# Attention and quantised-FFN kernel: placing the residual buffer at the top of SBUF, and issuing the final pass's hidden-state loads in groups of four steps with four semaphores

A Trainium2 kernel in raw Bass, reviewed for correctness before it was run.

## The reference

~~~python
import numpy as np
import jax
import jax.numpy as jnp
def _softmax(x, axis=-1):
    return jax.nn.softmax(x, axis=axis)
def _gelu(x):
    return jax.nn.gelu(x, approximate=True)
def _silu(x):
    return jax.nn.silu(x)
def _sigmoid(x):
    return jax.nn.sigmoid(x)
def _layernorm(x, axis=-1, eps=1e-05):
    m = jnp.mean(x, axis=axis, keepdims=True)
    v = jnp.var(x, axis=axis, keepdims=True)
    return (x - m) / jnp.sqrt(v + eps)
def _scatter_add(tgt, idx, src, axis=0):
    return tgt.at[idx].add(src)
def _segment_sum(src, seg, n):
    return jax.ops.segment_sum(src, seg, n)
kernel_name = 'mk_flamingo_gated_d1_seqx_r2_41d4cf'
def setup_inputs(seed: int=0):
    np.random.seed(seed)
    _w = jnp.asarray
    def _rec_inputs():
        import jax
        import jax.numpy as jnp
        _rk = jax.random.key(seed)
        x = -0.0002928 + 1 * jax.random.normal(jax.random.fold_in(_rk, 1), (4, 2048, 512), jnp.float32)
        _lenS = 2048 - jax.random.randint(jax.random.fold_in(_rk, 7), (4,), 0, max(1, 2048 // 4) + 1, jnp.int32)
        _lenS2 = 77 - jax.random.randint(jax.random.fold_in(_rk, 8), (4,), 0, max(1, 77 // 4) + 1, jnp.int32)
        _ctx_1024P = jax.random.normal(jax.random.fold_in(_rk, 11), (4, 16, 512), jnp.float32)
        _ctx_1024c = jax.random.dirichlet(jax.random.fold_in(_rk, 511), 0.3 * jnp.ones((16,), jnp.float32), (4, 77))
        _ctx_1024t = jnp.einsum('bsk,bkd->bsd', _ctx_1024c, _ctx_1024P)
        _ctx_1024t = _ctx_1024t * jax.lax.rsqrt(jnp.mean(jnp.square(_ctx_1024t)) + 1e-12) * 0.953939
        ctx_1024 = -1.39393e-06 + 0.999914 * (_ctx_1024t + 0.3 * jax.random.normal(jax.random.fold_in(_rk, 611), (4, 77, 512), jnp.float32))
        _validS = jnp.arange(2048)[None, :] < _lenS[:, None]
        _validS2 = jnp.arange(77)[None, :] < _lenS2[:, None]
        _causal = jnp.tril(jnp.ones((2048, 2048), dtype=bool))
        mask_1x1xSxS2_ik0 = jnp.where(jnp.broadcast_to(_validS2[0:1, None, None, :], (1, 1, 2048, 77)), 0, 1).astype(jnp.int32)
        _g = jax.random.normal(jax.random.fold_in(_rk, 9001), (2, 1), jnp.float32)
        _g = jnp.sign(_g) * jnp.maximum(jnp.abs(_g), 1.0) + (_g == 0) * 1.0
        g_xattn = _g[0]
        g_ffn = _g[1]
        return (x, ctx_1024, mask_1x1xSxS2_ik0, g_xattn, g_ffn)
    x, ctx_1024, mask_1x1xSxS2_ik0, g_xattn, g_ffn = _rec_inputs()
    def _L0_xattn_setup():
        import jax, jax.numpy as jnp
        import numpy as np
        import math
        B, S, D, H = (2, 1024, 512, 16)
        DK = D // H
        def _split_heads(x):
            b, s, _ = x.shape
            return x.reshape(b, s, H, DK).transpose(0, 2, 1, 3)
        key = jax.random.key(seed)
        ks = jax.random.split(key, 12)
        std = 1.0 / math.sqrt(D)
        inp = {'q': jax.random.normal(ks[0], (B, S, D), jnp.float32), 'k': jax.random.normal(ks[1], (B, S, D), jnp.float32), 'v': jax.random.normal(ks[2], (B, S, D), jnp.float32), 'mask': jnp.tril(jnp.ones((S, S), jnp.int32))[None, None, :, :], 'wq': jax.random.normal(ks[3], (D, D), jnp.float32) * std, 'bq': jax.random.normal(ks[4], (D,), jnp.float32) * std, 'wk': jax.random.normal(ks[5], (D, D), jnp.float32) * std, 'bk': jax.random.normal(ks[6], (D,), jnp.float32) * std, 'wv': jax.random.normal(ks[7], (D, D), jnp.float32) * std, 'bv': jax.random.normal(ks[8], (D,), jnp.float32) * std, 'wo': jax.random.normal(ks[9], (D, D), jnp.float32) * std, 'bo': jax.random.normal(ks[10], (D,), jnp.float32) * std}
        return inp
    _L0_xattn_all = _L0_xattn_setup()
    _L0_xattn_in = {k: v for k, v in _L0_xattn_all.items() if k in ('wq', 'bq', 'wk', 'bk', 'wv', 'bv', 'wo', 'bo')}
    del _L0_xattn_all
    def _L0_ffn_setup():
        import jax, jax.numpy as jnp
        import numpy as np
        QMAX = 127.0
        def _ste_round(v):
            return v + jax.lax.stop_gradient(jnp.round(v) - v)
        def _act_fake_quant(x, clip_factor):
            scale = jax.nn.sigmoid(clip_factor) * jnp.max(jnp.abs(x)) / QMAX
            return jnp.clip(_ste_round(x / scale), -QMAX - 1.0, QMAX) * scale
        def _weight_fake_quant(w):
            scale = jnp.max(jnp.abs(w), axis=1, keepdims=True) / QMAX
            return jnp.clip(_ste_round(w / scale), -QMAX - 1.0, QMAX) * scale
        key = jax.random.key(seed)
        k1, k2, k3, k4 = jax.random.split(key, 4)
        B, S, H, I = (8, 4096, 512, 1408)
        return {'x': jax.random.normal(k1, (B, S, H), dtype=jnp.float32), 'clip_x': jnp.full((1,), 4.0, dtype=jnp.float32), 'clip_down': jnp.full((1,), 4.0, dtype=jnp.float32), 'w_gate': jax.random.normal(k2, (I, H), dtype=jnp.float32) * 0.02, 'w_up': jax.random.normal(k3, (I, H), dtype=jnp.float32) * 0.02, 'w_down': jax.random.normal(k4, (H, I), dtype=jnp.float32) * 0.02}
    _L0_ffn_all = _L0_ffn_setup()
    _L0_ffn_in = {k: v for k, v in _L0_ffn_all.items() if k in ('clip_x', 'clip_down', 'w_gate', 'w_up', 'w_down')}
    del _L0_ffn_all
    return {'x': x, 'ctx_1024': ctx_1024, 'mask_1x1xSxS2_ik0': mask_1x1xSxS2_ik0, 'g_xattn': g_xattn, 'g_ffn': g_ffn, 'L0_xattn_wq': _L0_xattn_in['wq'], 'L0_xattn_bq': _L0_xattn_in['bq'], 'L0_xattn_wk': _L0_xattn_in['wk'], 'L0_xattn_bk': _L0_xattn_in['bk'], 'L0_xattn_wv': _L0_xattn_in['wv'], 'L0_xattn_bv': _L0_xattn_in['bv'], 'L0_xattn_wo': _L0_xattn_in['wo'], 'L0_xattn_bo': _L0_xattn_in['bo'], 'L0_ffn_clip_x': _L0_ffn_in['clip_x'], 'L0_ffn_clip_down': _L0_ffn_in['clip_down'], 'L0_ffn_w_gate': _L0_ffn_in['w_gate'], 'L0_ffn_w_up': _L0_ffn_in['w_up'], 'L0_ffn_w_down': _L0_ffn_in['w_down']}
def reference(x, ctx_1024, mask_1x1xSxS2_ik0, g_xattn, g_ffn, L0_xattn_wq, L0_xattn_bq, L0_xattn_wk, L0_xattn_bk, L0_xattn_wv, L0_xattn_bv, L0_xattn_wo, L0_xattn_bo, L0_ffn_clip_x, L0_ffn_clip_down, L0_ffn_w_gate, L0_ffn_w_up, L0_ffn_w_down):
    import jax
    import jax.numpy as jnp
    def _L0_xattn_ref(q, k, v, mask, wq, bq, wk, bk, wv, bv, wo, bo):
        import jax, jax.numpy as jnp
        import numpy as np
        import math
        B, S, D, H = (2, 1024, 512, 16)
        DK = D // H
        def _split_heads(x):
            b, s, _ = x.shape
            return x.reshape(b, s, H, DK).transpose(0, 2, 1, 3)
        query = _split_heads(q @ wq.T + bq)
        key_h = _split_heads(k @ wk.T + bk)
        value = _split_heads(v @ wv.T + bv)
        scale = 1.0 / math.sqrt(DK)
        scores = jnp.einsum('bhqd,bhkd->bhqk', query, key_h) * scale
        scores = jnp.where(mask == 0, jnp.float32(-1000000000.0), scores)
        attn = jax.nn.softmax(scores, axis=-1)
        x = jnp.einsum('bhqk,bhkd->bhqd', attn, value)
        x = x.transpose(0, 2, 1, 3).reshape(q.shape[0], -1, H * DK)
        return x @ wo.T + bo
    def _L0_ffn_ref(x, clip_x, clip_down, w_gate, w_up, w_down):
        import jax, jax.numpy as jnp
        import numpy as np
        QMAX = 127.0
        def _ste_round(v):
            return v + jax.lax.stop_gradient(jnp.round(v) - v)
        def _act_fake_quant(x, clip_factor):
            scale = jax.nn.sigmoid(clip_factor) * jnp.max(jnp.abs(x)) / QMAX
            return jnp.clip(_ste_round(x / scale), -QMAX - 1.0, QMAX) * scale
        def _weight_fake_quant(w):
            scale = jnp.max(jnp.abs(w), axis=1, keepdims=True) / QMAX
            return jnp.clip(_ste_round(w / scale), -QMAX - 1.0, QMAX) * scale
        xq = _act_fake_quant(x, clip_x[0])
        gate = jnp.einsum('bsh,ih->bsi', xq, _weight_fake_quant(w_gate))
        up = jnp.einsum('bsh,ih->bsi', xq, _weight_fake_quant(w_up))
        h = _act_fake_quant(jax.nn.silu(gate) * up, clip_down[0])
        return jnp.einsum('bsi,hi->bsh', h, _weight_fake_quant(w_down))
    x = x + jnp.tanh(g_xattn[0]) * _L0_xattn_ref(_layernorm(x, axis=-1), ctx_1024, ctx_1024, mask_1x1xSxS2_ik0, L0_xattn_wq, L0_xattn_bq, L0_xattn_wk, L0_xattn_bk, L0_xattn_wv, L0_xattn_bv, L0_xattn_wo, L0_xattn_bo)
    x = x + jnp.tanh(g_ffn[0]) * _L0_ffn_ref(_layernorm(x, axis=-1), L0_ffn_clip_x, L0_ffn_clip_down, L0_ffn_w_gate, L0_ffn_w_up, L0_ffn_w_down)
    return x
_drawn_inputs = setup_inputs
def setup_inputs(seed=0):
    import zlib
    import numpy as np
    out = dict(_drawn_inputs(seed))
    spreads = {}
    factors = {'L0_xattn_bq': 5.485, 'L0_xattn_bk': 8.0}
    for name, (base, spread) in spreads.items():
        noise = np.random.default_rng([zlib.crc32(name.encode()), seed]).standard_normal(out[name].shape)
        drawn = base * np.exp(spread * noise) if base else spread * noise
        out[name] = jnp.asarray(drawn.astype(out[name].dtype))
    for name, factor in factors.items():
        out[name] = (out[name] * factor).astype(out[name].dtype)
    return out
~~~

## The kernel before

This version passed the check below.

Parts that the change does not touch are left out, as marked.

~~~python
from contextlib import ExitStack
import numpy as np
import concourse.bass as bass
from concourse import mybir
from concourse.alu_op_type import AluOpType as ALU
f32 = mybir.dt.float32
f32r = mybir.dt.float32r
bf16 = mybir.dt.bfloat16
i8 = mybir.dt.int8
i32 = mybir.dt.int32
ACT = mybir.ActivationFunctionType
AX = mybir.AxisListType
B, S, D = 4, 2048, 512
KEYS = 77
H, DK = 16, 32
I = 1408
P = 128
TOK = 4 * P
CH = B * S // TOK
CB = S // TOK
DB = D // P
IB = I // P
HG = P // DK
G = H // HG
GK = HG * KEYS
HK = H * KEYS
ROWS = -(-GK // 3)
CUTS = [(r * ROWS, min(ROWS, GK - r * ROWS)) for r in range(3)]
NT = 3 * G
VP = -(-ROWS // 16) * 16
EPS = 1e-5
QMAX = 127.0
MASKED = -float(2 ** 60)
STEP = 256
STEPS = B * S // STEP
def wait(eng, sem, value):
    if not (isinstance(value, int) and value <= 0):
        eng.wait_ge(sem, value)
def wait_apart(eng, met_sem, met_value, sem, value):
    eng.wait_ge(met_sem, met_value)
    eng.wait_ge(sem, value)
def at_index(ap, axis, index):
    where = [slice(None)] * len(ap.shape)
    where[axis] = index if isinstance(index, int) else bass.ds(index, 1)
    got = ap[tuple(where)]
    return got if isinstance(index, int) else got.squeeze(axis)
def build(nc, x, ctx, mask, g_xattn, g_ffn, wq, bq, wk, bk, wv, bv, wo, bo, clip_x, clip_down,
          w_gate, w_up, w_down, out):
    stack = ExitStack()
    with stack:
        def sem(name):
            return stack.enter_context(nc.semaphore(name))
        size = {f32: 4, f32r: 4, i32: 4, bf16: 2, i8: 1}
        base = -(-nc.sbuf_base // 64) * 64
        def place(at, *tensors):
            made = []
            for name, shape, dt in tensors:
                made.append(nc.alloc_sbuf_tensor_at(name, shape, dt, offset=at))
                at += -(-int(np.prod(shape[1:])) * size[dt] // 32) * 32
            return [*made, at]
        (ident, identb, bq_sb, gates, wsc, sd, stat2, rstd2, gm, gmr, scl, hmax,
         newt, ve2, wam, small_end) = place(
            base,
            ("ident", [P, P], f32), ("identb", [P, P], bf16),
            ("bq_sb", [P, DB], f32),
            ("gates", [P, 4], f32),
            ("wsc", [P, 2, IB], f32),
            ("sd", [P, DB], f32),
            ("stat2", [P, 3, CH * 4], f32),
            ("rstd2", [P, CH * 4], f32),
            ("gm", [P, 2], f32), ("gmr", [P, 2], f32), ("scl", [P, 8], f32),
            ("hmax", [P, CH, 6], f32),
            ("newt", [P, 2, CH * 4], f32), ("ve2", [P, CH * 4], f32),
            ("wam", [P, 3, 2], f32))
        w_at = small_end
        W_T, Wd_T, w_end = place(w_at, ("W_T", [P, 2, DB, I], bf16), ("Wd_T", [P, IB, D], bf16))
        (raw, wi8, wbf, WqT_hi, WqT_lo, WoT_hi, WoT_lo, Kbd, Vbd, at) = place(
            w_end,
            ("raw", [P, I], f32), ("wi8", [P, I], i8), ("wbf", [P, I], bf16),
            ("WqT_hi", [P, DB, D], f32r), ("WqT_lo", [P, DB, D], f32r),
            ("WoT_hi", [P, DB, D], f32r), ("WoT_lo", [P, DB, D], f32r),
            ("Kbd", [P, 2, G, GK], f32r),
            ("Vbd", [VP, NT, P], f32))
        xnT_at = at
        xnT_hi, xnT_lo, at = place(at, ("xnT_hi", [P, DB, TOK], f32r), ("xnT_lo", [P, DB, TOK], f32r))
        oT_hi, oT_lo, _ = place(xnT_at, ("oT_hi", [P, DB, TOK], f32r), ("oT_lo", [P, DB, TOK], f32r))
        qT_at = at
        qT_hi, qT_lo, at = place(at, ("qT_hi", [P, DB, TOK], f32r), ("qT_lo", [P, DB, TOK], f32r))
        PT_at = at
        PT, at = place(at, ("PT", [ROWS, NT, TOK], f32))
        Pr_at = at
        Pr, at = place(at, ("Pr", [P, 4, HK], f32))
        xn_at = at
        (xn, xs, maskb, bo_sb, dscr, st1, mv1, ve1, y1, t1, r1, st2, mv2, mx, rs, ri, at) = place(
            at, ("xn", [P, 4, D], f32), ("xs", [P, 3, 4, D], f32), ("maskb", [P, S // P, KEYS], bf16),
            ("bo_sb", [P, D], f32), ("dscr", [P, D], f32),
            ("st1", [P, 4, 6], f32), ("mv1", [P, 4, 2], f32), ("ve1", [P, 4], f32), ("y1", [P, 4], f32),
            ("t1", [P, 4], f32), ("r1", [P, 4], f32), ("st2", [P, 4, 6], f32), ("mv2", [P, 3, 4], f32),
            ("mx", [P, 2, 8], f32), ("rs", [P, 2, H], f32), ("ri", [P, 2, H], f32))
        Kimg, _ = place(w_at, ("Kimg", [P, B, 2, G, GK], f32r))
        swk, swv, swq, _ = place(PT_at, ("swk", [P, DB, D], f32), ("swv", [P, DB, D], f32),
                                 ("swq", [P, DB, D], f32))
        Vimg, _ = place(PT_at, ("Vimg", [VP, B, NT, P], f32))
        swo, sctx, bk_sb, _ = place(Pr_at, ("swo", [P, DB, D], f32), ("sctx", [KEYS, B, D], f32),
                                    ("bk_sb", [P, DB], f32))
        WkT, WvT, _ = place(qT_at, ("WkT", [P, DB, D], f32), ("WvT", [P, DB, D], f32))
        ctxT, v_sb, bv_sb, _ = place(xnT_at, ("ctxT", [P, DB, B * KEYS], f32),
                                     ("v_sb", [KEYS, B, D], f32), ("bv_sb", [KEYS, D], f32))
        mask_i, _ = place(xn_at, ("mask_i", [P, S // P, KEYS], i32))
        xq_i8, xq, xqT, sil, hs, x2, at1 = place(
            w_end, ("xq_i8", [P, 4, D], i8), ("xq", [P, 4, D], bf16), ("xqT", [P, 2, DB, TOK], bf16),
            ("sil", [P, 2, TOK], f32), ("hs", [P, IB, TOK], f32), ("x2", [P, CH * 4, D], f32))
        hl, hi8, _ = place(w_end, ("hl", [P, 3, IB, STEP], f32), ("hi8", [P, 2, IB, STEP], i8))
        hq, y, sdrow, ones, _ = place(w_at, ("hq", [P, 2, IB, STEP], bf16), ("y", [P, 2, 2, D], f32),
                                      ("sdrow", [P, D], f32), ("ones", [P, P], f32))
        sdiag, _ = place(w_at + 2 * 2 * IB * STEP, ("sdiag", [P, D], f32))
        work = stack.enter_context(nc.psum_tensor("work", [P, 4, 512], f32))
        score = stack.enter_context(nc.psum_tensor("score", [P, 4, 512], f32))
        kimg_dram = nc.dram_tensor("kimg_dram", [P, B, 2 * G * GK], f32, kind="Internal").ap()
        vimg_dram = nc.dram_tensor("vimg_dram", [VP, B, NT * P], f32, kind="Internal").ap()
        x2_dram = nc.dram_tensor("x2_dram", [CH, P, 4, D], f32, kind="Internal").ap()
        h_dram = nc.dram_tensor("h_dram", [STEPS, P, IB, STEP], f32, kind="Internal").ap()
        x_in = x.rearrange("b s d -> (b s) d").rearrange("(c p j) d -> c p j d", p=P, j=4)
        x_out = out.rearrange("b s d -> (b s) d").rearrange("(c p j) d -> c p j d", p=P, j=4)
        wk_in, wv_in, wq_in, wo_in, ctx_in = map(sem, ("wk_in", "wv_in", "wq_in", "wo_in", "ctx_in"))
        small_in, mask_in, const_made, zero_made = map(sem, ("small_in", "mask_in", "const_made", "zero_made"))
        set_mm, set_hi, set_ev, gates_made = map(sem, ("set_mm", "set_hi", "set_ev", "gates_made"))
        kimg_out, vpiece, vimg_out, maskb_made, vzero = map(
            sem, ("kimg_out", "vpiece", "vimg_out", "maskb_made", "vzero"))
        x_loaded, k_loaded, v_loaded, x2_stored = map(sem, ("x_loaded", "k_loaded", "v_loaded", "x2_stored"))
        ln1_bn0, ln1_bn, ln1_step, ln1_log, ln1_pow, xn_made = map(
            sem, ("ln1_bn0", "ln1_bn", "ln1_step", "ln1_log", "ln1_pow", "xn_made"))
        xt_mm, xt_hi, xt_lo = map(sem, ("xt_mm", "xt_hi", "xt_lo"))
        q_mm, q_hi, q_lo = map(sem, ("q_mm", "q_hi", "q_lo"))
        s_mm, s_max, s_sub, exp_made, sum_made, ri_made, p_made = map(
            sem, ("s_mm", "s_max", "s_sub", "exp_made", "sum_made", "ri_made", "p_made"))
        pt_mm, pt_ev, o_mm, o_hi, o_lo = map(sem, ("pt_mm", "pt_ev", "o_mm", "o_hi", "o_lo"))
        y_mm, x_biased, x2_made = map(sem, ("y_mm", "x_biased", "x2_made"))
        ln2_bn, ln2_agg, ln2_dev, ln2_max, ln2_kept = map(
            sem, ("ln2_bn", "ln2_agg", "ln2_dev", "ln2_max", "ln2_kept"))
        raw_in, w_step, w_read, w_int, w_mm, w_ev = map(
            sem, ("raw_in", "w_step", "w_read", "w_int", "w_mm", "w_ev"))
        b1_step, b1_log, b1_pow, b1_red, xq_scaled = map(
            sem, ("b1_step", "b1_log", "b1_pow", "b1_red", "xq_scaled"))
        x2_in, xq_step, xq_made, xqt_mm, xqt_ev = map(
            sem, ("x2_in", "xq_step", "xq_made", "xqt_mm", "xqt_ev"))
        gu_mm, sil_made, h_made, h_max, f_end = map(sem, ("gu_mm", "sil_made", "h_made", "h_max", "f_end"))
        h_stored = [sem(f"h_stored{n}") for n in range(3)]
        b2_step, b2_red, sd_mm, sdrow_made = map(sem, ("b2_step", "b2_red", "sd_mm", "sdrow_made"))
        h_in = [sem(f"h_in{n}") for n in range(2)]
        hi8_made, hq_made, d_mm, y_scaled, y_made = map(
            sem, ("hi8_made", "hq_made", "d_mm", "y_scaled", "y_made"))
        y_out = [sem(f"y_out{n}") for n in range(2)]
        block = stack.enter_context(nc.Block())
        def slot(c, n):
            return c % n
        def tiles_of(t, n):
            return slice(t, t + n) if isinstance(t, int) else bass.ds(t, n)
        def heads(ap):
            return ap.rearrange("p g (h k) -> p g h k", k=KEYS)
        def pieces():
            for j in range(HG):
                for r, (lo, w) in enumerate(CUTS):
                    a, b = max(lo, j * KEYS), min(lo + w, (j + 1) * KEYS)
                    if a < b:
                        yield j, r, a - j * KEYS, b - j * KEYS, a - lo, b - lo
        LN1 = 9
        WS = 6
        GROUPS = [(0, 4), (4, 8), (8, IB)]
        PAIRS = -(-IB // 2)
        @block.sync
        def _(sp):
            def load_x(c):
                sp.dma_start(at_index(xs, 1, slot(c, 3)), at_index(x_in, 0, c)).then_inc(x_loaded, 16)
            def batch_of(c):
                return c // CB
            def load_k(c):
                sp.dma_start(Kbd[:].rearrange("p a g k -> p (a g k)").bitcast(f32),
                             at_index(kimg_dram, 1, batch_of(c))).then_inc(k_loaded, 16)
            def load_v(c):
                sp.dma_start(Vbd[:].rearrange("p t d -> p (t d)"),
                             at_index(vimg_dram, 1, batch_of(c))).then_inc(v_loaded, 16)
            def load_gate_up(i):
                for k, w in enumerate((w_gate, w_up)):
# ... lines 185 to 234 left out
            def store_x2(c):
                sp.wait_ge(x2_made, 4 * (c + 1))
                sp.wait_ge(ln2_dev, 4 * (c + 1))
                sp.dma_start(at_index(x2_dram, 0, c), at_index(xs, 1, slot(c + 3, 3))).then_inc(x2_stored, 16)
            def turn(c, load_raw=None, next_keys=True, next_x=True):
                sp.wait_ge(o_mm, 4 * c)
                load_v(c)
# ... lines 242 to 248 left out
                if next_x:
                    sp.wait_ge(x2_stored, 16 * c)
                    load_x(c + 2)
            with sp.Fori(1, IB) as c:
                turn(c, lambda: load_gate_up(c))
            with sp.Fori(IB, CH - 2) as c:
                turn(c, lambda: load_down(c - IB))
            turn(CH - 2, lambda: load_down(DB - 1), next_x=False)
            turn(CH - 1, next_keys=False, next_x=False)
            sp.wait_ge(x2_stored, 16 * (CH - 1))
            store_x2(CH - 1)
            sp.wait_ge(x2_stored, 16 * CH)
            sp.wait_ge(ln2_kept, CH)
            def load_x2(c):
                sp.dma_start(x2[:, tiles_of(4 * c, 4), :], at_index(x2_dram, 0, c)).then_inc(x2_in, 16)
            def store_h(c):
                for n, (a, b) in enumerate(GROUPS):
                    sp.wait_ge(h_made, IB * c + b)
                    for s in range(2):
                        sp.dma_start(at_index(h_dram, 0, 2 * c + s)[:, a:b, :],
                                     hs[:, a:b, s * STEP:(s + 1) * STEP]).then_inc(h_stored[n], 16)
            load_x2(0)
            sp.wait_ge(x2_in, 16)
            load_x2(1)
            with sp.Fori(0, CH - 2) as c:
                sp.wait_ge(x2_in, 16 * (c + 2))
                load_x2(c + 2)
                store_h(c)
            for c in (CH - 2, CH - 1):
                store_h(c)
            def load_h(q, half):
                sp.dma_start(at_index(hl, 1, slot(q, 3)), at_index(h_dram, 0, q)).then_inc(h_in[half], 16)
            def store_y(q, half):
                sp.wait_ge(y_made, q + 1)
                sp.dma_start(at_index(x_out, 0, q // 2)[:, 2 * half:2 * half + 2, :],
                             y[:, half]).then_inc(y_out[half], 16)
            for n in range(3):
                sp.wait_ge(h_stored[n], 32 * CH)
            sp.wait_ge(h_max, PAIRS * CH)
            for q in range(2):
                load_h(q, q)
            def pair(n):
                for half in range(2):
                    q = 2 * n + half
                    sp.wait_ge(h_in[half], 16 * n + 16)
                    wait(sp, hi8_made, q)
                    load_h(q + 2, half)
                    store_y(q, half)
            pair(0)
            with sp.Fori(1, STEPS // 2 - 1) as n:
                pair(n)
            for half in range(2):
                store_y(STEPS - 2 + half, half)
            for half in range(2):
                sp.wait_ge(y_out[half], 16 * STEPS // 2)
        @block.gpsimd
        def _(pool):
            nc.gpsimd.memset(ident[:], 0.0).then_inc(zero_made, 1)
            nc.gpsimd.memset(identb[:], 0.0).then_inc(zero_made, 1)
            pool.wait_ge(zero_made, 2)
            for eye in (ident, identb):
                nc.gpsimd.affine_select(out=eye[:], in_=eye[:], compare_op=ALU.not_equal, fill=1.0, base=0,
                                        pattern=[[-1, P]], channel_multiplier=1).then_inc(const_made, 1)
            nc.gpsimd.memset(Kimg[:].rearrange("p b a g k -> p (b a g k)").bitcast(i32), 0).then_inc(zero_made, 1)
            pool.wait_ge(set_mm, 16)
            nc.gpsimd.memset(Vimg[:].rearrange("p b t d -> p (b t d)"), 0.0).then_inc(vzero, 1)
            pool.wait_ge(gates_made, 3)
            with pool.Fori(0, CH) as c:
                pool.wait_ge(xn_made, 4 * c + 4)
                xc = at_index(xs, 1, slot(c, 3))
                nc.gpsimd.tensor_tensor(xc, xc, bo_sb[:].unsqueeze(1).to_broadcast([P, 4, D]),
                                        ALU.add).then_inc(x_biased, 1)
                for j in range(4):
                    pool.wait_ge(ri_made, 4 * c + j + 1)
                    pr = Pr[:, j, :].rearrange("p (h k) -> p h k", k=KEYS)
                    nc.gpsimd.tensor_tensor(pr, pr, ri[:, j % 2, :].unsqueeze(2).to_broadcast([P, H, KEYS]),
                                            ALU.mult).then_inc(p_made, 1)
            pool.wait_ge(b1_step, 6)
            nc.gpsimd.partition_all_reduce(gmr[:, 0:1], gm[:, 0:1], P, bass.bass_isa.ReduceOp.max).then_inc(b1_red, 1)
            pool.wait_ge(b2_step, 1)
            nc.gpsimd.partition_all_reduce(gmr[:, 1:2], gm[:, 1:2], P, bass.bass_isa.ReduceOp.max).then_inc(b2_red, 1)
            with pool.Fori(0, STEPS // 2) as n:
                q0 = 2 * n
                for half in range(2):
                    pool.wait_ge(y_scaled, 2 * q0 + 2 * half + 2)
                    nc.gpsimd.tensor_tensor(y[:, half], y[:, half], x2[:, bass.ds(2 * q0 + 2 * half, 2), :],
                                            ALU.add).then_inc(y_made, 1)
        @block.tensor
        def _(pe):
# ... lines 338 to 342 left out
            def take():
                n = use[0]
                use[0] += 1
                wait(pe, set_ev, n - 3)
                return work[:, n % 4, :]
            def transposed(src, rows, blocks):
# ... lines 349 to 379 left out
            def transpose_x(c):
                pe.wait_ge(xn_made, 4 * c + 4)
                for kb in range(DB):
                    if not (isinstance(c, int) and c == 0):
                        pe.wait_ge(q_lo, 4 * c - 3 + kb)
                    wait(pe, x2_made, 4 * c - 7 + kb)
                    for j in range(4):
                        last = nc.tensor.transpose(work[:, kb, j * P:(j + 1) * P],
                                                   xn[:, j, kb * P:(kb + 1) * P], ident[:])
                    last.then_inc(xt_mm, 1)
            def queries(c):
                pe.wait_ge(xt_lo, 4 * c + 4)
                for m in range(DB):
# ... lines 393 to 396 left out
                    last.then_inc(q_mm, 1)
            def transpose_p(c, after_queries=True):
                pe.wait_ge(p_made, 4 * c + 4)
                for n in range(NT):
# ... lines 401 to 420 left out
            def scores(c, half):
                j, hh = half // 2, half % 2
                if half == 0:
                    pe.wait_ge(q_lo, 4 * c + 4)
                    pe.wait_ge(k_loaded, 16 * c + 16)
                wait(pe, s_sub, 8 * c + half - 1)
                for b in range(2):
                    g = 2 * hh + b
# ... lines 429 to 483 left out
            def transpose_xq(c):
                pe.wait_ge(xq_made, c + 1)
                for n in range(2):
                    wait(pe, xqt_ev, 2 * c - 1 + n)
                    into = score[:, 2 + n, :].bitcast(bf16)
                    for kk in range(2):
# ... lines 490 to 497 left out
            def gate_up(c, half, it):
                if it == 0:
                    pe.wait_ge(xqt_ev, 2 * c + 2)
                wait(pe, h_made, IB * c + (it - 2 if it >= 3 else (-1, 0, -2)[it]))
                for k, psum in enumerate(pair_of(it)):
                    for kb in range(DB):
                        last = nc.tensor.matmul(psum, W_T[:, k, kb, it * P:(it + 1) * P], xqT[:, half, kb, :],
                                                start=(kb == 0), stop=(kb == DB - 1))
                last.then_inc(gu_mm, 1)
            def chunk(c, half, more=True):
                for it in range(IB):
                    gate_up(c, half, it)
# ... lines 510 to 524 left out
            pe.wait_ge(h_made, IB * CH)
            nc.tensor.matmul(score[:, 3, :], ones[:], sdiag[:], start=True, stop=True).then_inc(sd_mm, 1)
            def down(q, half):
                pe.wait_ge(hq_made, q + 1)
                for s in range(2):
                    wait(pe, y_scaled, 2 * q + s - 3)
                    for it in range(IB):
                        last = nc.tensor.matmul(work[:, 2 * half + s, :], hq[:, half, it, s * P:(s + 1) * P],
# ... lines 533 to 541 left out
        def _(act):
            nc_a = nc.scalar
            act.wait_ge(small_in, 128)
            nc_a.activation(gates[:, 2:4], gates[:, 2:4], ACT.Sigmoid).then_inc(gates_made, 1)
            nc_a.activation(gates[:, 0:2], gates[:, 0:2], ACT.Tanh).then_inc(gates_made, 1)
            for kb in range(DB):
                act.wait_ge(set_mm, 13 + kb)
                nc_a.activation(WqT_hi[:, kb, :], work[:, kb, :], ACT.Copy).then_inc(set_hi, 1)
            act.wait_ge(zero_made, 3)
            for m in range(DB):
# ... lines 552 to 559 left out
            for kb in range(DB):
                act.wait_ge(set_mm, 25 + kb)
                nc_a.activation(WoT_hi[:, kb, :], work[:, kb, :], ACT.Copy).then_inc(set_hi, 1)
            def rsqrt1(c):
                act.wait_ge(ln1_step, LN1 * c + 5)
                nc_a.activation(y1[:], ve1[:], ACT.Ln).then_inc(ln1_log, 1)
                act.wait_ge(ln1_log, c + 1)
                nc_a.activation(y1[:], y1[:], ACT.Exp, scale=-0.5).then_inc(ln1_pow, 1)
            def x_high(c):
                for kb in range(DB):
                    act.wait_ge(xt_mm, 4 * c + kb + 1)
                    if kb == 0:
                        act.wait_ge(vpiece, 16 * B * len(list(pieces())))
                    nc_a.activation(xnT_hi[:, kb, :], work[:, kb, :], ACT.Copy).then_inc(xt_hi, 1)
            def q_high(c):
                for m in range(DB):
# ... lines 576 to 578 left out
            def p_out(c, a, b):
                for n in range(a, b):
                    act.wait_ge(pt_mm, NT * c + n + 1)
                    w = CUTS[n % 3][1]
                    nc_a.activation(PT[:w, n, :], work[:w, n % 4, :], ACT.Copy).then_inc(pt_ev, 1)
            def exps(c, j):
                act.wait_ge(s_sub, 8 * c + 2 * j + 2)
                nc_a.activation(Pr[:, j, :], Pr[:, j, :], ACT.Exp, scale=DK ** -0.5).then_inc(exp_made, 1)
            def o_high(c, g):
                act.wait_ge(o_mm, 4 * c + g + 1)
                nc_a.activation(oT_hi[:, g, :], work[:, g, :], ACT.Copy).then_inc(o_hi, 1)
            def gate_up_out(i):
                act.wait_ge(w_mm, i + 1)
                into = W_T[:, :, :, i * P:(i + 1) * P] if isinstance(i, int) else W_T[:, :, :, bass.ds(i * P, P)]
                nc_a.activation(into.rearrange("p a b k -> p (a b) k"),
                                work[:, 3, :].bitcast(bf16).rearrange("p (a k) -> p a k", k=P),
                                ACT.Copy).then_inc(w_ev, 1)
            def down_out(d):
                act.wait_ge(w_mm, IB + 1 + d)
# ... lines 598 to 600 left out
                nc_a.activation(into[:, 8:IB, :],
                                work[:, 2, :].bitcast(bf16)[:, :(IB - 8) * P].rearrange("p (a k) -> p a k", k=P),
                                ACT.Copy).then_inc(w_ev, 1)
            def turn(c, weights_out, next_norm=True):
                x_high(c)
                q_high(c)
# ... lines 607 to 634 left out
            act.wait_ge(b1_step, 1)
            nc_a.activation(rstd2[:], ve2[:], ACT.Ln).then_inc(b1_log, 1)
            act.wait_ge(b1_log, 1)
            nc_a.activation(rstd2[:], rstd2[:], ACT.Exp, scale=-0.5).then_inc(b1_pow, 1)
            def xq_out(c, half):
                for n in range(2):
                    act.wait_ge(xqt_mm, 2 * c + n + 1)
                    if n == 0:
                        wait(act, gu_mm, IB * (c - 1))
                    nc_a.activation(xqT[:, half, 2 * n:2 * n + 2, :].rearrange("p a k -> p (a k)"),
                                    score[:, 2 + n, :].bitcast(bf16), ACT.Copy).then_inc(xqt_ev, 1)
            def silu(c, it):
                gate = pair[it % 3][0]
                act.wait_ge(gu_mm, IB * c + it + 1)
                wait(act, h_made, IB * c + (it - 1 if it >= 2 else 0))
                nc_a.activation(sil[:, it % 2, :], gate, ACT.Silu, scale=wsc[:, 0, it:it + 1]).then_inc(sil_made, 1)
            pair = [[work[:, 0, :]], [work[:, 2, :]], [score[:, 0, :]]]
            def chunk(c, half, more=True):
                for it in range(IB):
                    silu(c, it)
                    if it == 7 and more:
                        xq_out(c + 1, 1 - half)
            xq_out(0, 0)
            act.wait_ge(xq_scaled, 1)
            chunk(0, 0)
            chunk(1, 1)
            with act.Fori(1, CH // 2 - 1) as n:
                c0 = 2 * n
                chunk(c0, 0)
                chunk(c0 + 1, 1)
            chunk(CH - 2, 0)
            chunk(CH - 1, 1, more=False)
            def quantise(q, half, parity_count):
                act.wait_ge(h_in[half], parity_count)
                wait(act, hq_made, q - 1)
                nc_a.activation(hi8[:, half].rearrange("p a t -> p (a t)"),
                                at_index(hl, 1, slot(q, 3)).rearrange("p a t -> p (a t)"),
                                ACT.Copy, scale=scl[:, 3:4]).then_inc(hi8_made, 1)
            act.wait_ge(b2_step, 8)
            quantise(0, 0, 16)
            quantise(1, 1, 16)
            with act.Fori(1, STEPS // 2) as n:
                q0 = 2 * n
                for half in range(2):
                    quantise(q0 + half, half, 8 * q0 + 16)
        @block.vector
        def _(dve):
            v = nc.vector
            def plain(n, out, psum):
                dve.wait_ge(set_mm, n + 1)
                v.tensor_copy(out, psum).then_inc(set_ev, 1)
            for kb in range(DB):
                plain(kb, WkT[:, kb, :], work[:, kb, :])
            for kb in range(DB):
                plain(4 + kb, ctxT[:, kb, :], work[:, kb, :B * KEYS])
            for kb in range(DB):
                plain(8 + kb, WvT[:, kb, :], work[:, kb, :])
            for kb in range(DB):
                dve.wait_ge(set_hi, kb + 1)
                v.tensor_tensor(WqT_lo[:, kb, :], work[:, kb, :], WqT_hi[:, kb, :].bitcast(f32),
                                ALU.subtract).then_inc(set_ev, 1)
            for m in range(DB):
                dve.wait_ge(set_hi, 5 + m)
                for j in range(HG):
                    rows = slice(j * DK, (j + 1) * DK)
                    cols = slice(j * KEYS, (j + 1) * KEYS)
                    last = v.scalar_tensor_tensor(
                        Kimg[rows, :, 1, m, cols],
                        work[rows, m, :B * KEYS].rearrange("p (b k) -> p b k", k=KEYS),
                        bk_sb[rows, m:m + 1], Kimg[rows, :, 0, m, cols].bitcast(f32), ALU.add, ALU.subtract)
                last.then_inc(set_ev, 1)
            for b in range(B):
# ... lines 707 to 740 left out
            def norm1(c):
                dve.wait_ge(ln1_pow, c + 1)
                newton(y1[:], ve1[:], t1[:], r1[:], ln1_step, LN1 * c + 5)
                wait(dve, xt_mm, 4 * c)
                xc = at_index(xs, 1, slot(c, 3))
                for j in range(4):
                    v.tensor_scalar(xn[:, j, :], xc[:, j, :], mv1[:, j, 0:1], r1[:, j:j + 1],
                                    ALU.subtract, ALU.mult).then_inc(xn_made, 1)
            def x_low(c):
                for kb in range(DB):
                    dve.wait_ge(xt_hi, 4 * c + kb + 1)
                    v.tensor_tensor(xnT_lo[:, kb, :], work[:, kb, :], xnT_hi[:, kb, :].bitcast(f32),
                                    ALU.subtract).then_inc(xt_lo, 1)
            def q_low(c, next_norm=True):
                for m in range(DB):
                    dve.wait_ge(q_hi, 4 * c + m + 1)
# ... lines 757 to 761 left out
            def softmax(c, half):
                j, hh, n = half // 2, half % 2, half % 2
                dve.wait_ge(s_mm, 8 * c + half + 1)
                wait(dve, s_sub, 8 * c + half - 1)
                src = heads(score[:, 2 * n:2 * n + 2, :GK])
                m8 = mx[:, n, :].rearrange("p (g h) -> p g h", g=2)
                v.tensor_reduce(m8, src, AX.X, ALU.max).then_inc(s_max, 1)
                dve.wait_ge(s_max, 8 * c + half + 1)
                if half == 0:
                    wait(dve, pt_mm, NT * c)
                    dve.wait_ge(set_mm, 28)
                dst = Pr[:, j, hh * 2 * GK:(hh + 1) * 2 * GK].rearrange("p (g h k) -> p g h k", g=2, k=KEYS)
                v.tensor_tensor(dst, src, m8.unsqueeze(3).to_broadcast([P, 2, HG, KEYS]),
                                ALU.subtract).then_inc(s_sub, 1)
            def sums(c, j):
                dve.wait_ge(exp_made, 4 * c + j + 1)
                wait(dve, p_made, 4 * c + j - 1)
                v.tensor_reduce(rs[:, j % 2, :], Pr[:, j, :].rearrange("p (h k) -> p h k", k=KEYS),
                                AX.X, ALU.add).then_inc(sum_made, 1)
# ... lines 781 to 786 left out
            def residual(c, j):
                dve.wait_ge(y_mm, 4 * c + j + 1)
                dve.wait_ge(x_biased, c + 1)
                if j == 0:
                    wait(dve, ln2_kept, c)
                xt = at_index(xs, 1, slot(c + 3, 3))[:, j, :]
                v.scalar_tensor_tensor(xt, work[:, j, :], gates[:, 0:1], xt, ALU.mult, ALU.add).then_inc(x2_made, 1)
# ... lines 794 to 798 left out
                dve.wait_ge(ln2_agg, count)
                wait(dve, ln2_max, count - 1)
                v.tensor_scalar(dscr[:], xt, mv2[:, 0, j:j + 1], None, ALU.subtract).then_inc(ln2_dev, 1)
                dve.wait_ge(ln2_dev, count)
                v.tensor_reduce(mv2[:, 2, j:j + 1], dscr[:], AX.X, ALU.max,
                                apply_absolute_value=True).then_inc(ln2_max, 1)
                if j == 3:
                    dve.wait_ge(ln2_max, count)
                    v.tensor_copy(stat2[:, :, tiles_of(4 * c, 4)], mv2[:]).then_inc(ln2_kept, 1)
            def quantise_weights(block_no, parts, per_part, scale_to):
                n = WS * block_no
                dve.wait_ge(raw_in, 32 * block_no + 32)
                wait(dve, w_int, block_no)
                whole = raw[:, :parts * per_part].rearrange("p (a k) -> p a k", a=parts)
                v.tensor_reduce(wam[:, 0, :parts], whole, AX.X, ALU.max, apply_absolute_value=True).then_inc(w_step, 1)
                dve.wait_ge(w_step, n + 1)
                v.tensor_scalar(wam[:, 1, :parts], wam[:, 0, :parts], 1.0 / QMAX, None, ALU.mult).then_inc(w_step, 1)
# ... lines 816 to 824 left out
                dve.wait_ge(w_step, n + 6)
                wait(dve, w_mm, block_no)
                v.tensor_copy(wbf[:, :2 * cut], wi8[:, :2 * cut]).then_inc(w_int, 1)
            def gate_up_weights(i):
                to = wsc[:, :, i] if isinstance(i, int) else wsc[:, :, bass.ds(i, 1)].squeeze(2)
                quantise_weights(i, 2, D, to)
            def down_weights(d):
                to = sd[:, tiles_of(d, 1)]
                quantise_weights(IB + d, 1, I, to)
            def turn(c, weights_in, next_norm=True):
                x_low(c)
                q_low(c, next_norm)
# ... lines 837 to 896 left out
            dve.wait_ge(b1_red, 1)
            v.tensor_scalar(scl[:, 0:1], gmr[:, 0:1], gates[:, 2:3], 1.0 / QMAX, ALU.mult, ALU.mult).then_inc(b1_step, 1)
            dve.wait_ge(b1_step, 7)
            v.reciprocal(scl[:, 1:2], scl[:, 0:1]).then_inc(b1_step, 1)
            dve.wait_ge(b1_step, 8)
            v.tensor_scalar(rstd2[:], rstd2[:], scl[:, 1:2], None, ALU.mult).then_inc(b1_step, 1)
            dve.wait_ge(w_step, WS * (CH - 1))
            v.tensor_scalar(wsc[:], wsc[:], scl[:, 0:1], None, ALU.mult).then_inc(xq_scaled, 1)
            dve.wait_ge(b1_step, 9)
            dve.wait_ge(xq_scaled, 1)
            def quantise_x(c):
                dve.wait_ge(x2_in, 16 * c + 16)
                wait(dve, xq_made, c)
                for j in range(4):
                    t = tiles_of(4 * c + j, 1)
# ... lines 912 to 914 left out
                dve.wait_ge(xq_step, 4 * c + 5)
                wait(dve, xqt_mm, 2 * c)
                v.tensor_copy(xq[:], xq_i8[:]).then_inc(xq_made, 1)
            ups = [work[:, 1, :], work[:, 3, :], score[:, 1, :]]
            def hidden(c, it):
                for n, (a, _) in enumerate(GROUPS):
                    if it == a:
                        wait(dve, h_stored[n], 32 * c)
                if it == 0:
                    wait(dve, h_max, PAIRS * c)
                dve.wait_ge(sil_made, IB * c + it + 1)
                v.scalar_tensor_tensor(hs[:, it, :], ups[it % 3], wsc[:, 1, it:it + 1], sil[:, it % 2, :],
                                       ALU.mult, ALU.mult).then_inc(h_made, 1)
                if it % 2 or it == IB - 1:
                    dve.wait_ge(h_made, IB * c + it + 1)
                    a = it // 2 * 2
                    v.tensor_reduce(at_index(hmax, 1, c)[:, it // 2:it // 2 + 1],
                                    hs[:, a:it + 1, :].rearrange("p a t -> p (a t)"), AX.X, ALU.max,
                                    apply_absolute_value=True).then_inc(h_max, 1)
            def chunk(c, more=True):
                for it in range(IB):
                    hidden(c, it)
# ... lines 937 to 950 left out
            dve.wait_ge(b2_red, 1)
            v.tensor_scalar(scl[:, 2:3], gmr[:, 1:2], gates[:, 3:4], None, ALU.mult).then_inc(b2_step, 1)
            dve.wait_ge(b2_step, 6)
            v.tensor_scalar(scl[:, 4:5], scl[:, 2:3], 1.0 / QMAX, None, ALU.mult).then_inc(b2_step, 1)
            dve.wait_ge(b2_step, 7)
            v.reciprocal(scl[:, 3:4], scl[:, 4:5]).then_inc(b2_step, 1)
            v.tensor_scalar(scl[:, 5:6], scl[:, 4:5], gates[:, 1:2], None, ALU.mult).then_inc(b2_step, 1)
            dve.wait_ge(b2_step, 9)
            dve.wait_ge(sd_mm, 1)
            v.tensor_scalar(sdrow[:], score[:, 3, :], scl[:, 5:6], None, ALU.mult).then_inc(sdrow_made, 1)
            dve.wait_ge(sdrow_made, 1)
            def cast(q, half):
                dve.wait_ge(hi8_made, q + 1)
                wait(dve, d_mm, 2 * (q - 1))
                v.tensor_copy(hq[:, half], hi8[:, half]).then_inc(hq_made, 1)
            def scale(q, half, parity_count):
                wait(dve, y_out[half], parity_count)
                for s in range(2):
                    dve.wait_ge(d_mm, 2 * q + s + 1)
# ... lines 970 to 985 left out
_INS = ["x", "ctx_1024", "mask_1x1xSxS2_ik0", "g_xattn", "g_ffn", "L0_xattn_wq", "L0_xattn_bq",
        "L0_xattn_wk", "L0_xattn_bk", "L0_xattn_wv", "L0_xattn_bv", "L0_xattn_wo", "L0_xattn_bo",
        "L0_ffn_clip_x", "L0_ffn_clip_down", "L0_ffn_w_gate", "L0_ffn_w_up", "L0_ffn_w_down"]
def kernel(**inputs):
# ... lines 990 to 993 left out
    for name in _INS:
        a = np.ascontiguousarray(inputs[name])
        arrays[f"in_{name}"] = a
        args.append(nc.dram_tensor(f"in_{name}", a.shape, mybir.dt.from_np(a.dtype), kind="ExternalInput").ap())
    args.append(nc.dram_tensor("out_x", (B, S, D), f32, kind="ExternalOutput").ap())
# ... lines 999 to 1002 left out
~~~

## The change

The residual buffer `x2` moves from just behind `hs` to the top of usable SBUF, which leaves room below it for the FFN buffers. The last pass reloads, quantises and down-projects the hidden states; its loops on the sync engine and ScalarE are unrolled by four steps instead of two. Each of four consecutive loads gets its own `h_in` semaphore, so the sync engine no longer waits on `h_in` itself before issuing a later load. The three `hl` slots and the two `hi8` slots stay as they were.

~~~diff
--- before.py
+++ after.py
@@ -51,8 +51,9 @@
         def sem(name):
             return stack.enter_context(nc.semaphore(name))
         size = {f32: 4, f32r: 4, i32: 4, bf16: 2, i8: 1}
         base = -(-nc.sbuf_base // 64) * 64
+        USABLE = 229368
         def place(at, *tensors):
             made = []
             for name, shape, dt in tensors:
                 made.append(nc.alloc_sbuf_tensor_at(name, shape, dt, offset=at))
@@ -106,11 +107,12 @@
         WkT, WvT, _ = place(qT_at, ("WkT", [P, DB, D], f32), ("WvT", [P, DB, D], f32))
         ctxT, v_sb, bv_sb, _ = place(xnT_at, ("ctxT", [P, DB, B * KEYS], f32),
                                      ("v_sb", [KEYS, B, D], f32), ("bv_sb", [KEYS, D], f32))
         mask_i, _ = place(xn_at, ("mask_i", [P, S // P, KEYS], i32))
-        xq_i8, xq, xqT, sil, hs, x2, at1 = place(
+        xq_i8, xq, xqT, sil, hs, _ = place(
             w_end, ("xq_i8", [P, 4, D], i8), ("xq", [P, 4, D], bf16), ("xqT", [P, 2, DB, TOK], bf16),
-            ("sil", [P, 2, TOK], f32), ("hs", [P, IB, TOK], f32), ("x2", [P, CH * 4, D], f32))
+            ("sil", [P, 2, TOK], f32), ("hs", [P, IB, TOK], f32))
+        x2, _ = place((USABLE - CH * 4 * D * 4) // 64 * 64, ("x2", [P, CH * 4, D], f32))
         hl, hi8, _ = place(w_end, ("hl", [P, 3, IB, STEP], f32), ("hi8", [P, 2, IB, STEP], i8))
         hq, y, sdrow, ones, _ = place(w_at, ("hq", [P, 2, IB, STEP], bf16), ("y", [P, 2, 2, D], f32),
                                       ("sdrow", [P, D], f32), ("ones", [P, P], f32))
         sdiag, _ = place(w_at + 2 * 2 * IB * STEP, ("sdiag", [P, D], f32))
@@ -146,9 +148,9 @@
             sem, ("x2_in", "xq_step", "xq_made", "xqt_mm", "xqt_ev"))
         gu_mm, sil_made, h_made, h_max, f_end = map(sem, ("gu_mm", "sil_made", "h_made", "h_max", "f_end"))
         h_stored = [sem(f"h_stored{n}") for n in range(3)]
         b2_step, b2_red, sd_mm, sdrow_made = map(sem, ("b2_step", "b2_red", "sd_mm", "sdrow_made"))
-        h_in = [sem(f"h_in{n}") for n in range(2)]
+        h_in = [sem(f"h_in{n}") for n in range(4)]
         hi8_made, hq_made, d_mm, y_scaled, y_made = map(
             sem, ("hi8_made", "hq_made", "d_mm", "y_scaled", "y_made"))
         y_out = [sem(f"y_out{n}") for n in range(2)]
         block = stack.enter_context(nc.Block())
@@ -275,10 +277,10 @@
                 load_x2(c + 2)
                 store_h(c)
             for c in (CH - 2, CH - 1):
                 store_h(c)
-            def load_h(q, half):
-                sp.dma_start(at_index(hl, 1, slot(q, 3)), at_index(h_dram, 0, q)).then_inc(h_in[half], 16)
+            def load_h(q, k):
+                sp.dma_start(at_index(hl, 1, slot(q, 3)), at_index(h_dram, 0, q)).then_inc(h_in[k], 16)
             def store_y(q, half):
                 sp.wait_ge(y_made, q + 1)
                 sp.dma_start(at_index(x_out, 0, q // 2)[:, 2 * half:2 * half + 2, :],
                              y[:, half]).then_inc(y_out[half], 16)
@@ -286,20 +288,19 @@
                 sp.wait_ge(h_stored[n], 32 * CH)
             sp.wait_ge(h_max, PAIRS * CH)
             for q in range(2):
                 load_h(q, q)
-            def pair(n):
-                for half in range(2):
-                    q = 2 * n + half
-                    sp.wait_ge(h_in[half], 16 * n + 16)
-                    wait(sp, hi8_made, q)
-                    load_h(q + 2, half)
-                    store_y(q, half)
-            pair(0)
-            with sp.Fori(1, STEPS // 2 - 1) as n:
-                pair(n)
-            for half in range(2):
-                store_y(STEPS - 2 + half, half)
+            def four_steps(m, last=False):
+                for k in range(4):
+                    q = 4 * m + k
+                    if not (last and k >= 2):
+                        wait(sp, hi8_made, q)
+                        load_h(q + 2, (k + 2) % 4)
+                    store_y(q, k % 2)
+            four_steps(0)
+            with sp.Fori(1, STEPS // 4 - 1) as m:
+                four_steps(m)
+            four_steps(STEPS // 4 - 1, last=True)
             for half in range(2):
                 sp.wait_ge(y_out[half], 16 * STEPS // 2)
         @block.gpsimd
         def _(pool):
@@ -663,21 +664,20 @@
                 chunk(c0, 0)
                 chunk(c0 + 1, 1)
             chunk(CH - 2, 0)
             chunk(CH - 1, 1, more=False)
-            def quantise(q, half, parity_count):
-                act.wait_ge(h_in[half], parity_count)
-                wait(act, hq_made, q - 1)
-                nc_a.activation(hi8[:, half].rearrange("p a t -> p (a t)"),
-                                at_index(hl, 1, slot(q, 3)).rearrange("p a t -> p (a t)"),
-                                ACT.Copy, scale=scl[:, 3:4]).then_inc(hi8_made, 1)
+            def four_steps(m):
+                for k in range(4):
+                    q = 4 * m + k
+                    act.wait_ge(h_in[k], 16 * m + 16)
+                    wait(act, hq_made, q - 1)
+                    nc_a.activation(hi8[:, k % 2].rearrange("p a t -> p (a t)"),
+                                    at_index(hl, 1, slot(q, 3)).rearrange("p a t -> p (a t)"),
+                                    ACT.Copy, scale=scl[:, 3:4]).then_inc(hi8_made, 1)
             act.wait_ge(b2_step, 8)
-            quantise(0, 0, 16)
-            quantise(1, 1, 16)
-            with act.Fori(1, STEPS // 2) as n:
-                q0 = 2 * n
-                for half in range(2):
-                    quantise(q0 + half, half, 8 * q0 + 16)
+            four_steps(0)
+            with act.Fori(1, STEPS // 4) as m:
+                four_steps(m)
         @block.vector
         def _(dve):
             v = nc.vector
             def plain(n, out, psum):
~~~

## The check

The check is the build for the chip, then a run in the instruction-level simulator with its race detector on. The run must end, and the outputs must be finite and agree with the reference within bounds. The ways it can end:

A. it passes
B. a data race: two accesses to the same memory (SBUF, PSUM or DRAM) that nothing orders, a PSUM bank conflict among them
C. a semaphore race: a wait that different increments can meet, or an increment or clear that is not ordered with a wait and can change what the wait sees
D. deadlock or hang: instructions wait on each other for ever, whether the build finds the cycle, the simulator stops, or the run times out
E. NaN or inf turns up in an output or on the way
F. wrong values: finite, but they differ from the reference by more than the check allows
G. a read of memory that was never written or still holds another tile's data, or an access out of bounds
H. the build refuses the kernel: no space, an operand or instruction that the hardware rules do not allow, or a check of the builder such as low-precision accumulation
I. the chip stops the program with an error

## The review, before the run

**Placement of `x2`.** `CH * 4 * D * 4` is 131072 bytes. The start is (229368 − 131072) // 64 * 64 = 98240 and the end is 229312.
- The small tensors take 3264 bytes and the two weights 33792, so `w_end` is base + 37056. The five tensors before `x2` take 40960, so `hs` ends at base + 78016. `hl` and `hi8` end lower, at base + 76480.
- The attention phase ends at base + 212800 and already fitted, so base is at most about 16.5 KiB. `hs` therefore ends at or below about 94.6 KB, under 98240, and nothing in the FFN phase overlaps `x2`.
- The upper bound is the one figure the page cannot prove. The Trainium skill's SBUF page gives 224 KiB active, less 16 KiB of DMA scratch. If the scratch lies below `nc.sbuf_base`, the old layout ended at 229184 or above, and 229312 fits. If it lies at the top, the build would refuse or the scratch would be overwritten. 229368 is 224 KiB minus 8, which looks like a limit read off the builder.

**New overlap with attention buffers.** With base near 16 KiB, chunk 15 now covers `dscr`, `st1` through `ri`, which the old placement left alone.
- Every `load_x2` follows `sp.wait_ge(x2_stored, 16 * CH)` and `sp.wait_ge(ln2_kept, CH)`.
- `ln2_kept` is raised by the last copy out of `mv2`, after `ln2_max`, so the `dscr` reads are finished.
- `ri` is read by the multiply that raises `p_made`, which precedes `pt_mm`, `o_mm`, `y_mm` and `x2_made`. `mx`, `rs`, `r1` and `mv1` lie on the same chain.
- The first chunks cover `Kbd` and `Vbd`, whose PE reads precede `y_mm`.
- The visible FFN scalars (`newt`, `ve2`, `rstd2`, `gm`, `scl`) are in the small region. Some vector lines are elided; a late use of an attention scratch buffer there would be a fault, but none is suggested.

**`hl` slots.** `load_h(q + 2)` writes slot (q + 2) % 3, last used by step q − 1. `wait(sp, hi8_made, q)` means quantise steps 0 to q − 1 are complete, so the slot has been read. At q = 0 the wait is skipped and slot 2 is fresh. Its bytes over `hs` are released by the `h_stored` and `h_max` waits that precede all loads.

**`h_in` semaphores.** Step s uses `h_in[s % 4]`: the first loads use 0 and 1, then `(k + 2) % 4`.
- ACT waits for `16 * m + 16` on `h_in[k]`, which is the (m+1)th load on it.
- The previous load on the semaphore used by step q + 2 is step q − 2. `hi8_made >= q` covers that step's quantise, which itself waited for the load. At most one load per semaphore is in flight, and its increments cannot meet an earlier wait.
- This replaces the removed `sp.wait_ge(h_in[half], ...)`.

**Trip counts.** `STEPS` is 32. SP runs m = 0, 1 to 6, and 7 with `last=True`; the last trip loads 30 and 31 only. That makes 2 + 28 + 2 = 32 loads and 32 stores. ACT runs m = 0 and 1 to 7, so 32 quantise steps.

**`hi8` and `y`.** `wait(act, hq_made, q - 1)` frees the half used by q − 2. `k % 2` equals q % 2, so it matches `cast`, `store_y` and `down`. `y_out` totals 16 × 16, as the final wait expects.

**Deadlock.** Step q on SP needs quantise q − 1 to issue its load and `y_made` ≥ q + 1 to store; the loads up to step q + 1 are already issued by then, and so are the stores up to q − 1. No cycle arises.

**Build.** Two more semaphores bring the declared total to about 93. Index forms such as `(4m + k + 2) % 3` and `q // 2` are of kinds used before. Arithmetic and dtypes do not change.

The place that deserves the least trust is the constant `USABLE`.

A 87%, B 3%, C 2%, D 1%, E 1%, F 1%, G 1%, H 4%, I 0%

Forecast: A

## The result

The version passed the check.

## An earlier try

An earlier version of this change failed with a data race:

~~~text
RaceCondition: Single-core race (core 0)
READ(x2_118) without proper synchronization with prior op WRITE(hi8_120) which is Activation instruction #738, but this READ is only synchronized with Activation instructions through #737.
Prior Instruction I-3814 : ACT Activation wait:S[hq_made]>=1 out=[dt.int8@hi8_120_set:[[5632, 128], [1, 2816]]] in=[dt.float32@hl_119_set+5632:[[11264, 128], [1, 2816]], 0, dt.float32@scl_59_set+3:[[8, 128], [1, 1]], 0] func=ActivationFunctionType.Copy  update:S[hi8_made]++1
Current Instruction I-595 :  PL TensorTensor out=[dt.float32@y_122_set:[[2048, 128], [1, 1024]]] in=[dt.float32@y_122_set:[[2048, 128], [1, 1024]], dt.float32@x2_118_set:R[Pool_tmp_600][[32768, 128], [1, 1024]]] op=AluOpType.add  update:S[y_made]++1
~~~

From that version to this one:

~~~diff
--- before.py
+++ after.py
@@ -106,19 +106,19 @@
                                     ("bk_sb", [P, DB], f32))
         WkT, WvT, _ = place(qT_at, ("WkT", [P, DB, D], f32), ("WvT", [P, DB, D], f32))
         ctxT, v_sb, bv_sb, _ = place(xnT_at, ("ctxT", [P, DB, B * KEYS], f32),
                                      ("v_sb", [KEYS, B, D], f32), ("bv_sb", [KEYS, D], f32))
         mask_i, _ = place(xn_at, ("mask_i", [P, S // P, KEYS], i32))
         xq_i8, xq, xqT, sil, hs, _ = place(
             w_end, ("xq_i8", [P, 4, D], i8), ("xq", [P, 4, D], bf16), ("xqT", [P, 2, DB, TOK], bf16),
             ("sil", [P, 2, TOK], f32), ("hs", [P, IB, TOK], f32))
         x2, _ = place((USABLE - CH * 4 * D * 4) // 64 * 64, ("x2", [P, CH * 4, D], f32))
-        hl, hi8, _ = place(w_end, ("hl", [P, 4, IB, STEP], f32), ("hi8", [P, 2, IB, STEP], i8))
+        hl, hi8, _ = place(w_end, ("hl", [P, 3, IB, STEP], f32), ("hi8", [P, 2, IB, STEP], i8))
         hq, y, sdrow, ones, _ = place(w_at, ("hq", [P, 2, IB, STEP], bf16), ("y", [P, 2, 2, D], f32),
                                       ("sdrow", [P, D], f32), ("ones", [P, P], f32))
         sdiag, _ = place(w_at + 2 * 2 * IB * STEP, ("sdiag", [P, D], f32))
         work = stack.enter_context(nc.psum_tensor("work", [P, 4, 512], f32))
         score = stack.enter_context(nc.psum_tensor("score", [P, 4, 512], f32))
         kimg_dram = nc.dram_tensor("kimg_dram", [P, B, 2 * G * GK], f32, kind="Internal").ap()
         vimg_dram = nc.dram_tensor("vimg_dram", [VP, B, NT * P], f32, kind="Internal").ap()
         x2_dram = nc.dram_tensor("x2_dram", [CH, P, 4, D], f32, kind="Internal").ap()
         h_dram = nc.dram_tensor("h_dram", [STEPS, P, IB, STEP], f32, kind="Internal").ap()
@@ -273,36 +273,37 @@
             sp.wait_ge(x2_in, 16)
             load_x2(1)
             with sp.Fori(0, CH - 2) as c:
                 sp.wait_ge(x2_in, 16 * (c + 2))
                 load_x2(c + 2)
                 store_h(c)
             for c in (CH - 2, CH - 1):
                 store_h(c)
             def load_h(q, k):
-                sp.dma_start(hl[:, k], at_index(h_dram, 0, q)).then_inc(h_in[k], 16)
+                sp.dma_start(at_index(hl, 1, slot(q, 3)), at_index(h_dram, 0, q)).then_inc(h_in[k], 16)
             def store_y(q, half):
                 sp.wait_ge(y_made, q + 1)
                 sp.dma_start(at_index(x_out, 0, q // 2)[:, 2 * half:2 * half + 2, :],
                              y[:, half]).then_inc(y_out[half], 16)
             for n in range(3):
                 sp.wait_ge(h_stored[n], 32 * CH)
             sp.wait_ge(h_max, PAIRS * CH)
-            for q in range(3):
+            for q in range(2):
                 load_h(q, q)
             def four_steps(m, last=False):
                 for k in range(4):
                     q = 4 * m + k
-                    if not (last and k):
-                        sp.wait_ge(hi8_made, q + 1)
-                        load_h(q + 3, (k + 3) % 4)
+                    if not (last and k >= 2):
+                        wait(sp, hi8_made, q)
+                        load_h(q + 2, (k + 2) % 4)
                     store_y(q, k % 2)
-            with sp.Fori(0, STEPS // 4 - 1) as m:
+            four_steps(0)
+            with sp.Fori(1, STEPS // 4 - 1) as m:
                 four_steps(m)
             four_steps(STEPS // 4 - 1, last=True)
             for half in range(2):
                 sp.wait_ge(y_out[half], 16 * STEPS // 2)
         @block.gpsimd
         def _(pool):
             nc.gpsimd.memset(ident[:], 0.0).then_inc(zero_made, 1)
             nc.gpsimd.memset(identb[:], 0.0).then_inc(zero_made, 1)
             pool.wait_ge(zero_made, 2)
@@ -664,19 +665,19 @@
                 chunk(c0 + 1, 1)
             chunk(CH - 2, 0)
             chunk(CH - 1, 1, more=False)
             def four_steps(m):
                 for k in range(4):
                     q = 4 * m + k
                     act.wait_ge(h_in[k], 16 * m + 16)
                     wait(act, hq_made, q - 1)
                     nc_a.activation(hi8[:, k % 2].rearrange("p a t -> p (a t)"),
-                                    hl[:, k].rearrange("p a t -> p (a t)"),
+                                    at_index(hl, 1, slot(q, 3)).rearrange("p a t -> p (a t)"),
                                     ACT.Copy, scale=scl[:, 3:4]).then_inc(hi8_made, 1)
             act.wait_ge(b2_step, 8)
             four_steps(0)
             with act.Fori(1, STEPS // 4) as m:
                 four_steps(m)
         @block.vector
         def _(dve):
             v = nc.vector
             def plain(n, out, psum):
~~~

## Which parts matter

Each of these was run through the same check:

- the change without its part at lines 279 to 280 (from `def load_h(q, half):`) of the kernel before: passed the check
- the change without its part at lines 290 to 301 (from `def pair(n):`) of the kernel before: deadlocked ("DeadlockException: Deadlock detected! / simulate(): machine quiescent with 5 timeline(s) still parked — deadlock: /   core 0 I-3801: parked on SemWait { wait: SyncWait { sync_type: semaphore, id: 184, ant_name: Some("h_in2"), wait_mode: sem_ge_imm, wait_value: Some(16), wait_reg: None }, receive_overhead_ns: 4 }")
- the change without its part at lines 667 to 679 (from `def quantise(q, half, parity_count):`) of the kernel before: deadlocked ("DeadlockException: Deadlock detected! / simulate(): machine quiescent with 5 timeline(s) still parked — deadlock: /   core 0 I-3871: parked on SemWait { wait: SyncWait { sync_type: semaphore, id: 182, ant_name: Some("h_in0"), wait_mode: sem_ge_reg, wait_value: None, wait_reg: Some("Activation_tmp_3867") }, receive_overhead_ns: 4 }")

## Why

**SBUF layout.** `x2` starts at (229368 − 131072) // 64 * 64 = 98240. `w_end` is base + 37056, so `hs` ends at base + 78016. With three slots of 11264 bytes plus 5632 bytes for `hi8`, the last pass ends at base + 76480.
- The attention scratch ends at base + 212800 and passed before. If 229368 is the limit, base is at most 16568. Then `hs` ends by 94584, at least 3656 bytes below `x2`.

The earlier try shows how thin this is.
- Its four slots put `hi8` at base + 82112 to base + 87744. The race names a write of `hi8` against a read of `x2`.
- The printed write waits on `hq_made` ≥ 1 and reads `hl` at element 5632, which is slot 2. It is therefore step q = 2, writing the first half of `hi8`.
- For that half to reach `x2`, base + 84928 must exceed 98240, so base is above 13312. Pool's `x2` read is ordered behind a finite set of quantise steps, and this one was not among them.
- Ordering alone would not have repaired it: step 0 writes the same half of `hi8`, in order, before the first add reads those `x2` bytes, so residual data would be lost without any race.

The passing version drops the fourth slot, and no byte is shared.

**`hl` slots.** `load_h(q + 2, ...)` writes slot (q + 2) % 3, which step q − 1 read. `wait(sp, hi8_made, q)` means steps 0 to q − 1 have been quantised. By the waits shown it is not the sole guard: from q = 1 on, `store_y(q - 1, ...)`, earlier on SP, waits for `y_made` ≥ q, which follows the same quantise (a version without the `hi8_made` wait was not run).

**`h_in` semaphores.** The load for step s raises `h_in[s % 4]`, and ACT waits for `16 * m + 16` on `h_in[k]`.
- The previous load on the same semaphore belongs to step q − 2. ACT waited for it before the quantise that `hi8_made >= q` covers, so only one load per semaphore is in flight.
- With two semaphores the previous load would be step q's own, which that wait does not cover. At q = 0 the old code needed `sp.wait_ge(h_in[half], 16 * n + 16)` for this reason.

**The two sides must change together.** The runs show it.
- With the old SP part kept, `load_h(q + 2, half)` raises only `h_in[0]` and `h_in[1]`. ACT parks on `h_in2` ≥ 16, its wait for q = 2. SP then stops at `store_y(1, ...)`: the vector engine casts step 2, which needs that step's quantise, before it scales step 1.
- With the old ACT part kept, the wait for q = 2 is `h_in[0]` ≥ 32. That needs the second load on it, step 4. SP issues step 4 at q = 2, after `store_y(1, ...)`, which needs q = 2 quantised, since the vector engine casts step 2 before it scales step 1. By this count `h_in0` stops at 16. The tool prints the semaphore but not the value.
- Leaving out lines 279 to 280 passed. That part only renames a parameter.

**Counts.** SP issues 2 + 28 + 2 = 32 loads, since `last and k >= 2` drops only the loads at q = 30 and 31. ACT runs 32 steps. The earlier try's condition `last and k`, if kept with two loads ahead, would skip load 31 and starve ACT on `h_in[3]` (not run).

**Not settled.** The exact base is not printed. The `x2` move was not run apart from the rest. By arithmetic the old place, base + 78016, would also clear `hi8` with three slots, by 1536 bytes. No run shows whether the new schedule is faster. The Pool read in the race starts `y` at element 0, so it belongs to an even step; with base at most 16568, the `x2` tiles of the first trip, 98240 to 102336, are the ones that this half of `hi8` can reach. What orders that read behind the quantise steps is left open, because part of the vector loop is elided.

## On a chip

A simulator pass leaves open whether the hand-placed top of SBUF is truly free on the device: the Trainium skill's SBUF page counts 224 KiB active with 16 KiB reserved for DMA descriptors. The race implies a base above 13312, which fits that reserve lying at the bottom, but nothing shown states it. No chip run or timing is shown.

## The review in hindsight

The forecast was right. Two steps decided it. The first was the placement sum: `hs` ending at or below about 94.6 KB and `hl` and `hi8` lower still, under 98240. The second was the pairing of `hi8_made >= q` with step q − 2 as the previous load on the same `h_in`. The earlier try failed on exactly the first sum with one more slot, and the deadlocks with one side left old confirm the mapping that the review traced.

The ranking holds for the version reviewed, whose lower boundary was closed and whose upper one the page cannot prove, but it points away from the earlier fault. The review ended with "The place that deserves the least trust is the constant `USABLE`", looking at the upper end of `x2`. The earlier race was at the lower end, where `x2` meets the buffers below it. The review closed that boundary correctly, but did not remark that its margin is smaller than one 11264-byte `hl` slot.

## What to carry to other kernels

When buffers sit at hand-computed addresses, work out the end of each one against the start of its neighbour with the base that is worst for that pair (here the largest the old layout allows), and redo the sum whenever a slot count changes. An overlap may be reported as a race between two differently named tensors; check whether both must hold data at the same time, for then the cure is space, not another semaphore. When loads are spread over more semaphores, change the incrementing and the waiting side together, and check that the previous load on each semaphore has been waited for before the next one is issued; the Trainium skill's DMA page asks for one semaphore per in-flight slot.
